# A change to a kernel

A Trainium2 kernel in raw Bass. Each change is traced through the code before it is run; then its result is given, and at the end why.

## The inputs

From the reference program:

~~~python
kernel_name = 'mk_perceiver_d2_seqx_r4_b472a0'
~~~

The reference program's inputs, by name, type and shape:

~~~text
x: float32 [1, 128, 256]
ctx_512: float32 [1, 12544, 128]
L0_xattn_Wq: float32 [256, 256]
L0_xattn_bq: float32 [256]
L0_xattn_Wk: float32 [128, 256]
L0_xattn_bk: float32 [256]
L0_xattn_Wv: float32 [128, 256]
L0_xattn_bv: float32 [256]
L0_xattn_Wo: float32 [256, 256]
L0_xattn_bo: float32 [256]
L0_attn_Wq: float32 [256, 1024]
L0_attn_Wk: float32 [256, 1024]
L0_attn_Wv: float32 [256, 1024]
L0_attn_Wo: float32 [1024, 256]
L0_attn_bo: float32 [256]
L0_ffn_ln_gamma: float32 [256]
L0_ffn_ln_beta: float32 [256]
L0_ffn_gate_w: float32 [8, 256]
L0_ffn_w1: float32 [8, 512, 256]
L0_ffn_w2: float32 [8, 256, 512]
L1_xattn_Wq: float32 [256, 256]
L1_xattn_Wkv: float32 [512, 128]
L1_xattn_Wo: float32 [256, 256]
L1_attn_Wq: float32 [256, 256]
L1_attn_Wk: float32 [256, 256]
L1_attn_Wv: float32 [256, 256]
L1_attn_Wu: float32 [256, 256]
L1_attn_Wo: float32 [256, 256]
L1_ffn_Wg: float32 [16, 256]
L1_ffn_We_gate: float32 [16, 128, 256]
L1_ffn_We_up: float32 [16, 128, 256]
L1_ffn_We_down: float32 [16, 256, 128]
L1_ffn_Ws_gate: float32 [512, 256]
L1_ffn_Ws_up: float32 [512, 256]
L1_ffn_Ws_down: float32 [256, 512]
L1_ffn_Wsg: float32 [1, 256]
~~~

## The kernel

This version passes the check below. Parts that the changes do not touch are left out, as marked.

~~~python
from contextlib import ExitStack
import concourse.bass as bass
import numpy as np
from concourse import mybir
F32 = mybir.dt.float32
BF16 = mybir.dt.bfloat16
ALU = mybir.AluOpType
ACT = mybir.ActivationFunctionType
AX = mybir.AxisListType
P = 128
D = 256
DC = D // P
CD = 128
KEYS = 12544
HEADS = 16
HD = D // HEADS
VW = HD + 1
TILES = KEYS // P
CHUNK = 1792
CHUNKS = KEYS // CHUNK
CT = CHUNK // P
UNIT = 448
UNITS = KEYS // UNIT
UPC = CHUNK // UNIT
GT = 7
GROUPS = TILES // GT
FIRST = CHUNKS + 1
GPC = CT // GT
GH = 8
BATCHES = 4
REST_SLOTS = 2
PREP = (("K", 0, 1), ("K", 1, 3), ("K", 2, 5), ("K", 3, 7), ("V", 0, 9), ("V", 1, 10), ("V", 2, 11), ("V", 3, 13))
FIRST_PREP = (("K", 0), ("K", 1), ("V", 0), ("K", 2), ("V", 1), ("K", 3), ("V", 2), ("V", 3))
V_TILES = ((0, 3), (3, 6), (6, 10), (10, 14))
V_BEFORE_MAX = 3
HALF_READ = 3
K_AT = {j: n for kind, n, j in PREP if kind == "K"}
V_AT = {j: n for kind, n, j in PREP if kind == "V"}
MAX_AHEAD = 6
EARLY = -(-MAX_AHEAD // UPC)
STACK = 6 * HD
QPART = (0, 0, 0, 1, 1, 2)
KROWS = ((0, 3), (48, 2), (80, 1))
SROWS = STACK + 3
LH, LD = 16, 64
LEPS = 1e-3
E0, F0 = 8, 512
E1, F1 = 16, 128
FS = 512
SLOTS1 = E1 + FS // F1
EPP = SLOTS1 // (GH // 2)
LN_EPS = 1e-5
_CONSTS = {"ident": P, "causal": P, "numsel": 2 * P - HD, "densel": 2 * P - HD, "blockdiag": P,
           "rev0": E0, "rev1": E1, "onecol": 31, "spread": LH * LD}
def _const_at(name):
    at = 0
    for n, w in _CONSTS.items():
        if n == name:
            return at, at + w
        at += w
# ... lines 61 to 63 left out
    def put(name, a):
        lo, hi = _const_at(name)
        out[:, lo:hi] = a
# ... lines 67 to 78 left out
def program(nc, a, out):
    ctx = ExitStack()
    with ctx:
        def sb(name, shape, dt=F32):
            return ctx.enter_context(nc.sbuf_tensor(name, shape, dt))
        sems = {}
        def sem(name):
            if name not in sems:
                sems[name] = ctx.enter_context(nc.semaphore(name))
            return sems[name]
        k_scratch = nc.dram_tensor("k_scratch", [2, HEADS, 3, HD, KEYS], BF16, kind="Internal").ap()
        v_scratch = nc.dram_tensor("v_scratch", [2 * HEADS, P, TILES * VW], F32, kind="Internal").ap()
        q_scratch = nc.dram_tensor("q_scratch", [2, 3, D, P], BF16, kind="Internal").ap()
        consts = sb("consts", [P, sum(_CONSTS.values())])
        def const(name):
            lo, hi = _const_at(name)
            return consts[:, lo:hi]
        ident, causal, blockdiag = const("ident"), const("causal"), const("blockdiag")
        numsel, densel, onecol, spread = const("numsel"), const("densel"), const("onecol"), const("spread")
# ... lines 98 to 103 left out
        wo = sb("wo", [P, 2, DC, D])
# ... lines 105 to 107 left out
        xs = sb("xs", [P, 7, D])
        xb = sb("xb", [P, 2, D])
# ... lines 110 to 113 left out
        attnT = sb("attnT", [P, DC, P])
        rden = sb("rden", [P, DC, P])
# ... lines 116 to 133 left out
        w2 = region_w[:, 0:32 * D].rearrange("p (f c) -> p f c", f=32)
# ... lines 135 to 137 left out
        o_heads = sb("o_heads", [P, HEADS, P])
        PARTS = CHUNK * 3 // 2
        VRING = GH * CT * VW
# ... lines 141 to 160 left out
        q2T = linq[:, 0:2, :]
        kvu = o_heads[:, 0:6, :].rearrange("p a b -> p (a b)")
        kvm = linq[:, 2:4, :]
        o2 = linq[:, 4:6, :].rearrange("p a b -> p (a b)")
        o2sq = linq[:, 6:8, :].rearrange("p a b -> p (a b)")
        o2T = link[:, 0:2, :]
        h1T = vbuf[:, :, :].rearrange("p a b -> p (a b)")[:, 0:20 * P].rearrange("p (e n) -> p e n", e=20)
        acc = link[:, 0:8, :].rearrange("p a b -> p (a b)").rearrange("p (s c) -> p s c", s=4)
        silu_g = probs[:, :, 0:4 * P]
        psum = ctx.enter_context(nc.psum_tensor("psum", [P, 8, 512], F32))
        bank = [psum[:, b, :] for b in range(8)]
        s_slots = [psum[:, 0:2, :].rearrange("p a b -> p (a b)"), psum[:, 2:4, :].rearrange("p a b -> p (a b)")]
        o_bank = bank[4]
        x_bank = bank[5]
        a_banks = [bank[6], bank[7]]
        block = ctx.enter_context(nc.Block())
        KREST_AHEAD, VBATCH_AHEAD = 2, BATCHES
        REDUCED_AHEAD = 2
        SPLIT_AHEAD = REST_SLOTS
        STORED_K, STORED_V = 16 * GH, 16
        def prep_use(p, c):
            return FIRST // 2 + CHUNKS * p + c - FIRST
        def halves(eng, layer, pair):
            for half in range(2):
                p = (2 * layer + half + 1) % 4
                some = lambda c: c if p else None
                first = half * (GH // 2)
                with eng.Fori(first, first + GH // 2 - 1) as i:
                    c = 2 * (i - first) + p % 2
                    pair(i, False, p, (some(c), some(c + 1)))
                pair(first + GH // 2 - 1, half == 1, p, (None if p % 2 else some(CHUNKS - 1), None))
        def batch_tiles(m):
            return range(*V_TILES[m])
        def once(eng, name, *pairs):
            for dst, src in pairs:
                eng.dma_start(dst, src).then_inc(sem(name), 16)
            return 16 * len(pairs)
        on_all = lambda v: v.rearrange("(a n) -> a n", a=1).broadcast_to([P, v.shape[0]])
        def vcols(buf, t):
            return vbuf[:, buf, t * VW:t * VW + 32]
        def stack(eng, layer, h, buf, cols, name):
            for row, parts in KROWS:
                rows = parts * HD
                eng.dma_start(kstack[row:row + rows, buf, cols],
                              k_scratch[layer, bass.ds(h, 1)].rearrange("a s d k -> (a s d) k")[0:rows, cols])\
                    .then_inc(sem(name), 16)
        @block.sync
        def _(sp):
# ... lines 209 to 211 left out
            def load_ctx(c, buf, half):
                at = half * (CHUNK // 2)
                sp.dma_start(ctx_buf[buf][:, at:at + CHUNK // 2],
                             a["ctxT"][:, bass.ds(c * CHUNK + at, CHUNK // 2)])\
                    .then_inc(sem(f"ctx_loaded{buf}_{half}"), 16)
            def store_k(p, c, g, buf):
                sp.wait_ge(sem("k_unit_split"), SPLIT_AHEAD + UPC * (g + 1))
                for h in range(GH):
                    sp.dma_start(k_scratch[p // 2, GH * (p % 2) + h, :, :, bass.ds(c * CHUNK, CHUNK)]
                                 .rearrange("s d k -> d s k"), k_parts[buf][h * HD:(h + 1) * HD])\
                        .then_inc(sem(f"k_stored{buf}"), 16)
            def store_v(p, c, g, buf):
                sp.wait_ge(sem("v_batch_done"), VBATCH_AHEAD + BATCHES * (g + 1))
                sp.dma_start(v_scratch[GH * p:GH * (p + 1), :, bass.ds(c * CT * VW, CT * VW)]
                             .rearrange("h p n -> p h n"),
                             v_ring[buf].rearrange("p h t c -> p h (t c)")).then_inc(sem(f"v_stored{buf}"), 16)
# ... lines 228 to 235 left out
            def stack_q(layer):
                sp.wait_ge(sem("q_split"), layer + 1)
                for g in range(DC):
                    sp.dma_start(q_scratch[layer, :, g * P:(g + 1) * P, :].rearrange("s r n -> r s n"), qp[:, g])\
                        .then_inc(sem("q_stored"), 16)
                sp.wait_ge(sem("q_stored"), 16 * DC * (layer + 1))
                for b, s in enumerate(QPART):
                    sp.dma_start(qstack[b * HD:(b + 1) * HD, :, :],
                                 q_scratch[layer, s].rearrange("(h d) n -> d h n", d=HD))\
                        .then_inc(sem("q_stacked"), 16)
            def after_chunk(p, c, g, buf, ahead=None):
                if ahead is not None:
                    sp.wait_ge(sem("v_in_psum"), BATCHES * (g + 1))
                    for half in range(2):
                        load_ctx(c + ahead, buf, half)
                store_k(p, c, g, buf)
                store_v(p, c, g, buf)
# ... lines 253 to 259 left out
            def load_k(layer, h, buf, c):
                stack(sp, layer, h, buf, slice(c * CHUNK, (c + 1) * CHUNK), f"k_loaded{buf}_{c}")
            def load_v(layer, h, buf):
                sp.dma_start(vbuf[:, buf, 0:TILES * VW],
                             v_scratch[bass.ds(layer * HEADS + h, 1)].rearrange("a p n -> p (a n)"))\
                    .then_inc(sem(f"v_loaded{buf}"), 16)
            def load_ones(buf):
                sp.dma_start(kstack[STACK:SROWS, buf, :], a["ones"]).then_inc(sem(f"ones_loaded{buf}"), 16)
            def second_stack_start(layer):
                for c in range(EARLY):
                    load_k(layer, 1, 1, c)
            after_chunk(0, CHUNKS - 1, CHUNKS - 1, 0, 2)
            sp.wait_ge(sem("v_in_psum"), BATCHES * FIRST)
            second_stack_start(0)
            for buf, uses in ((0, FIRST // 2), (1, FIRST // 2 - 1)):
# ... lines 275 to 279 left out
            def attention_loads(layer):
# ... lines 281 to 286 left out
                else:
                    store_v(3, 0, 3 * CHUNKS, 0)
                    store_k(3, 0, 3 * CHUNKS, 0)
                    sp.wait_ge(sem("k_in_psum"), UPC * (3 * CHUNKS + 1))
                    sp.wait_ge(sem("v_in_psum"), BATCHES * (3 * CHUNKS + 1))
                    for half in range(2):
                        load_ctx(1, 0, half)
# ... lines 294 to 304 left out
                def head(h, par, more, p, c, new_piece, extra=None):
                    g = CHUNKS * (p or 0) + c if p else None
                    for cc in range(CHUNKS):
                        if more:
                            sp.wait_ge(sem("scores_done"), (base + h) * GROUPS + GPC * (cc + 1))
                            if new_piece:
                                sp.wait_ge(sem("k_stored0"), STORED_K * (prep_use(new_piece, cc) + 2))
# ... lines 312 to 314 left out
                        if p and cc == 5 and not (isinstance(c, int) and c == CHUNKS - 1):
                            sp.wait_ge(sem("v_in_psum"), BATCHES * g + HALF_READ)
                            load_ctx(c + 1, 0, 0)
                        if extra and cc == 5:
                            extra()
                    if p:
                        if not (isinstance(c, int) and c == CHUNKS - 1):
                            sp.wait_ge(sem("v_in_psum"), BATCHES * (g + 1))
                            load_ctx(c + 1, 0, 1)
                        store_v(p, c, g, 0)
                    if more:
                        sp.wait_ge(sem("head_done"), base + h + 1)
                        if new_piece:
                            sp.wait_ge(sem("v_stored0"), STORED_V * (prep_use(new_piece, CHUNKS) + 1))
                        load_v(layer, h + 2, par)
                for half in range(2):
# ... lines 331 to 334 left out
                        def lin_in():
                            cols = bass.ds(n * (3072 // 4), 3072 // 4)
                            once(sp, "lin_weights_loaded",
                                 (lin_w[:, :, cols], a["lin_w"].rearrange("(k p) n -> p k n", p=P)[:, :, cols]))
                        def lin_out():
                            once(sp, "lin_weights_loaded",
                                 (lin_wo[:, bass.ds(2 * n, 2), :],
                                  a["lin_wo"].rearrange("(f p) c -> p f c", p=P)[:, bass.ds(2 * n, 2), :]))
                        def experts_in():
                            cols = bass.ds(n * EPP * P, EPP * P)
                            for s in range(2):
                                once(sp, "experts_loaded",
                                     (we_in[:, :, s, cols], a["we_in"][:, s, cols].rearrange("(k p) f -> p k f", p=P)))
                        def experts_out():
                            once(sp, "experts_loaded",
                                 (we_out[:, bass.ds(n * EPP, EPP), :],
                                  a["we_out"].rearrange("(e p) c -> p e c", p=P)[:, bass.ds(n * EPP, EPP), :]))
# ... lines 352 to 364 left out
                    head(2 * i, 0, half == 0, None if p % 2 else p, CHUNKS - 1, new_piece, beside[0])
                    if layer == 0 and half == 1:
                        sp.wait_ge(sem("k_stored0"), STORED_K * (prep_use(2, CHUNKS) + 1))
                        sp.wait_ge(sem("v_stored0"), STORED_V * (prep_use(2, CHUNKS) + 1))
                        once(sp, "w1_loaded", (w1[:, :, :], a["w1"].rearrange("(k p) n -> p k n", p=P)))
                    head(2 * i + 1, 1, half == 0, None, 0, new_piece, beside[1])
                    if layer == 1 and half == 0:
                        for part in range(2):
                            sp.wait_ge(sem(f"ctx_loaded0_{part}"), 16 * (prep_use(3, CHUNKS) + 1))
                        once(sp, "lin2_weights_loaded",
                             (w_q2, a["w_q2"].rearrange("(k p) n -> p k n", p=P)),
                             (w_o2, a["w_o2"].rearrange("(k p) n -> p k n", p=P)))
            attention_loads(0)
            sp.wait_ge(sem("head_done"), HEADS)
            load_ones(0)
            for c in range(CHUNKS):
                load_k(1, 0, 0, c)
            second_stack_start(1)
            w2_rows = a["w2"].rearrange("(f p) c -> p f c", p=P)
            sp.wait_ge(sem("lin_v_in_psum"), 2)
            once(sp, "w2_loaded", (w2[:, 0:24, :], w2_rows[:, 0:24, :]))
            sp.wait_ge(sem("block_out"), 2)
            once(sp, "w2_loaded", (w2[:, 24:32, :], w2_rows[:, 24:32, :]))
            for h in range(2):
                load_v(1, h, h)
            sp.wait_ge(sem("h0_in_psum"), E0)
            for half in range(2):
                load_ctx(0, 0, half)
            sp.wait_ge(sem("expert_in_psum"), E0)
            load_ones(1)
            stack_q(1)
            attention_loads(1)
            sp.wait_ge(sem("out_ready"), 1)
            sp.dma_start(out, xs[:, 6, :]).then_inc(sem("out_stored"), 16)
            sp.wait_ge(sem("out_stored"), 16)
        @block.tensor
        def _(pe):
            mm, tr = pe.matmul, pe.transpose
            def transpose_xhat(k, src, slot, b):
                for c in range(DC):
                    ins = tr(bank[b][:, c * P:(c + 1) * P], src[:, c * P:(c + 1) * P], ident)
                ins.then_inc(sem("xhatT_in_psum"), 1)
            def project_q(layer, par, b):
                for g in range(DC):
                    for c in range(DC):
                        ins = mm(bank[b][:, g * P:(g + 1) * P], wq[:, layer, c, g * P:(g + 1) * P],
                                 xhatT[:, par, c, :], start=(c == 0), stop=(c == DC - 1))
                ins.then_inc(sem("q_in_psum"), 1)
            pe.wait_ge(sem("kv_weights_loaded"), 64)
            def k_unit(p, buf, n, b):
                mm(b[:, 0:UNIT], wk[:, p * P:(p + 1) * P], ctx_buf[buf][:, n * UNIT:(n + 1) * UNIT],
                   start=True, stop=True).then_inc(sem("k_in_psum"), 1)
            def v_batch(p, buf, m, b):
                for k, t in enumerate(batch_tiles(m)):
                    ins = mm(b[:, k * P:(k + 1) * P], ctx_buf[buf][:, t * P:(t + 1) * P], wv[:, p * P:(p + 1) * P],
                             start=True, stop=True)
                ins.then_inc(sem("v_in_psum"), 1)
            def max_matmul(n, a_, qh, keys):
                pe.wait_ge(sem("unit_reduced"), REDUCED_AHEAD + n - 1)
                mm(a_banks[a_ % 2][:, 0:UNIT], qstack[0:STACK, bass.ds(qh, 1), :], keys, start=True, stop=True)\
                    .then_inc(sem("unit_in_psum"), 1)
            def first_stack_units(c, par, uses):
                pe.wait_ge(sem("q_stacked"), 96)
                pe.wait_ge(sem(f"first_stack_loaded{par}"), 48 * (uses + 1))
                for n in range(UPC):
                    max_matmul(UPC * c + n, n, 0, kstack[0:STACK, 0, bass.ds(c * CHUNK + n * UNIT, UNIT)])
            def first_prep(c, use, buf, stack=True, p=0):
                for kind, n in FIRST_PREP:
                    if kind == "K":
                        if n % 2 == 0:
                            pe.wait_ge(sem(f"ctx_loaded{buf}_{n // 2}"), 16 * (use + 1))
                        pe.wait_ge(sem("k_rest_done"), UPC * c + n + 1)
                        k_unit(p, buf, n, bank[n % 2])
                    else:
                        if stack and n == BATCHES - 1:
                            first_stack_units(c - 2, buf, use - 1)
                        pe.wait_ge(sem("v_batch_done"), BATCHES * c + n + 1)
                        v_batch(p, buf, n, bank[2 + n])
            first_prep(0, 0, 0, stack=False)
# ... lines 444 to 456 left out
            def chunk_before_layer1():
                g = 3 * CHUNKS
                for half in range(2):
                    pe.wait_ge(sem(f"ctx_loaded0_{half}"), 16 * (prep_use(3, 0) + 1))
                for m in range(BATCHES):
                    v_batch(3, 0, m, bank[4 + m])
                for n in range(UPC):
                    pe.wait_ge(sem("k_rest_done"), UPC * g + n + 1)
                    k_unit(3, 0, n, bank[2 + n % 2])
            def attention(layer):
                base = layer * HEADS
                def max_unit(h, par, a_, loads=None):
                    n = (base + h) * UNITS + a_
                    if a_ % UPC == 0:
                        pe.wait_ge(sem(f"k_loaded{par}_{a_ // UPC}"),
                                   48 * (layer * (HEADS // 2) + loads + (1 if par else 0)))
                    max_matmul(n, a_, h, kstack[0:STACK, par, a_ * UNIT:(a_ + 1) * UNIT])
                def max_row(h, par):
                    pe.wait_ge(sem("negmax_split"), base + h + 1)
                    tr(x_bank[96:99, 0:P // 2].bitcast(BF16), negparts[:, par, :], identb[:, :])\
                        .then_inc(sem("negmax_in_psum"), 1)
                def prep_beside(p, c, j):
                    g = CHUNKS * p + c
                    for at, (kind, n, beside) in enumerate(PREP):
                        if beside != j:
                            continue
                        if kind == "K" and n % 2 == 0:
                            pe.wait_ge(sem(f"ctx_loaded0_{n // 2}"), 16 * (prep_use(p, c) + 1))
                        if at == 0:
                            pe.wait_ge(sem("v_batch_done"), VBATCH_AHEAD + BATCHES * g)
                        elif PREP[at - 1][0] == "K":
                            pe.wait_ge(sem("k_rest_done"), KREST_AHEAD + UPC * g + PREP[at - 1][1] + 1)
                        else:
                            pe.wait_ge(sem("v_batch_done"), VBATCH_AHEAD + BATCHES * g + PREP[at - 1][1] + 1)
                        if kind == "K":
                            k_unit(p, 0, n, x_bank)
                        else:
                            v_batch(p, 0, n, x_bank)
                def scores(h, par, j):
                    if j == 0:
                        pe.wait_ge(sem("qstack_max_ready"), base + h + 1)
                        pe.wait_ge(sem(f"ones_loaded{par}"), 16 * (layer + 1))
                    for t in range(GT):
                        key = (j * GT + t) * P
                        ins = mm(s_slots[j % 2][:, t * P:(t + 1) * P], kstack[0:SROWS, par, key:key + P],
                                 qstack[0:SROWS, bass.ds(h, 1), :], start=True, stop=True)
                    ins.then_inc(sem("scores_done"), 1)
                def values(h, par, j, loads):
                    pe.wait_ge(sem("exp_done"), (base + h) * GROUPS + j + 1)
                    if j == 0:
                        pe.wait_ge(sem("o_copied"), base + h + 1)
                        pe.wait_ge(sem(f"v_loaded{par}"), 16 * (layer * (HEADS // 2) + loads + 1))
                        pe.wait_ge(sem("vbuf_padded"), layer + 1)
                    for t in range(GT):
                        tile, g = j * GT + t, (j * GT + t) % 4
                        ins = mm(o_bank[32 * g:32 * g + 32, 0:P], vcols(par, tile),
                                 probs[:, j % 2, t * P:(t + 1) * P], start=(tile < 4), stop=(tile >= TILES - 4))
                    if j == GROUPS - 1:
                        ins.then_inc(sem("head_done"), 1)
                pe.wait_ge(sem("k_rest_done"), KREST_AHEAD + UPC * (CHUNKS * (2 * layer + 1) + 1))
                pe.wait_ge(sem("v_batch_done"), VBATCH_AHEAD + BATCHES * (CHUNKS * (2 * layer + 1) + 1))
                pe.wait_ge(sem("q_stacked"), 96 * (layer + 1))
                if layer == 1:
# ... lines 520 to 525 left out
                def pair(i, last, p, chunks):
                    for par in range(2):
                        h = 2 * i + par
                        end = last and par == 1
                        for j in range(GROUPS):
                            if j == GROUPS - 2 and not end:
                                if chunks[par] is not None:
                                    pe.wait_ge(sem("v_batch_done"),
                                               VBATCH_AHEAD + BATCHES * (CHUNKS * p + chunks[par]) + V_BEFORE_MAX)
                                max_row(h + 1, 1 - par)
                            if j < GROUPS - 1:
                                scores(h, par, j + 1)
                            elif not end:
                                scores(h + 1, 1 - par, 0)
                            def unit(a_):
                                if a_ < UNITS and not end:
                                    max_unit(h + 1, 1 - par, a_, i + par)
                                elif a_ >= UNITS and not last:
                                    max_unit(h + 2, par, a_ - UNITS, i + 1)
                            unit(2 * j + MAX_AHEAD)
                            if chunks[par] is not None:
                                prep_beside(p, chunks[par], j)
                            unit(2 * j + 1 + MAX_AHEAD)
                            values(h, par, j, i)
                halves(pe, layer, pair)
                for g in range(DC):
                    for hh in range(8):
                        h = 8 * g + hh
                        pe.wait_ge(sem("o_copied"), 1 + base + h + 1)
                        lo = P - HD - HD * hh
                        mm(bank[g][:, 0:P], numsel[:, lo:lo + P], o_heads[:, h, :], start=(hh == 0), stop=(hh == 7))
                    for hh in range(8):
                        lo = P - HD - HD * hh
                        ins = mm(bank[2 + g][:, 0:P], densel[:, lo:lo + P], o_heads[:, 8 * g + hh, :],
                                 start=(hh == 0), stop=(hh == 7))
                    ins.then_inc(sem("o_gathered"), 1)
                pe.wait_ge(sem("attnT_ready"), layer + 1)
                pe.wait_ge(sem("mid_weights_loaded"), 16 * 11)
                for g in range(DC):
                    ins = mm(bank[6][:, 0:D], attnT[:, g, :], wo[:, layer, g, :], start=(g == 0), stop=(g == DC - 1))
                ins.then_inc(sem("block_out"), 1)
            def normed(k, b):
                pe.wait_ge(sem("xhat_ready"), k + 1 if k < 3 else k)
                transpose_xhat(k, xhat, 0, b)
            pe.wait_ge(sem("identb_ready"), 1)
            attention(0)
            normed(1, 0)
            pe.wait_ge(sem("lin_weights_loaded"), 32 * (GH // 2))
            pe.wait_ge(sem("xhatT_ready"), 2)
            for m in range(2):
                for f in range(8):
                    for c in range(DC):
                        ins = mm(bank[1 + 2 * m + f // 4][:, (f % 4) * P:(f % 4 + 1) * P],
                                 lin_w[:, c, 1024 * m + f * P:1024 * m + (f + 1) * P], xhatT[:, 1, c, :],
                                 start=(c == 0), stop=(c == DC - 1))
# ... lines 581 to 618 left out
            def expert_in0(e):
                b = 1 + e % 2
                if e >= 2:
                    pe.wait_ge(sem("h0_ready"), e - 1)
                for f in range(4):
                    for c in range(DC):
                        at = e * F0 + f * P
                        ins = mm(bank[b][:, f * P:(f + 1) * P], w1[:, c, at:at + P], xhatT[:, 0, c, :],
                                 start=(c == 0), stop=(c == DC - 1))
                ins.then_inc(sem("h0_in_psum"), 1)
            def gate_logits(w, n, b, par):
                for c in range(DC):
                    ins = mm(bank[b][:, 0:n], xhatT[:, par, c, :], w[:, c, :], start=(c == 0), stop=(c == DC - 1))
                ins.then_inc(sem("logits_in_psum"), 1)
            expert_in0(0)
            expert_in0(1)
            pe.wait_ge(sem("rn_ready"), 1)
            transpose_xhat(3, rn, 0, 3)
            pe.wait_ge(sem("xhatT_ready"), 4)
            gate_logits(gate0, E0, 0, 1)
            pe.wait_ge(sem("w2_loaded"), 32)
            for e in range(E0):
                if e >= 1 and e + 1 < E0:
                    expert_in0(e + 1)
                b = 4 + e % 4
                if e >= 4:
                    pe.wait_ge(sem("expert_mixed"), e - 3)
                pe.wait_ge(sem("h0_ready"), e + 1)
                for f in range(4):
                    ins = mm(bank[b][:, 0:D], h0T[:, 4 * e + f, :], w2[:, 4 * e + f, :], start=(f == 0), stop=(f == 3))
                ins.then_inc(sem("expert_in_psum"), 1)
            normed(4, 0)
            pe.wait_ge(sem("xhatT_ready"), 5)
            project_q(1, 0, 1)
            pe.wait_ge(sem("expert_mixed"), E0)
            chunk_before_layer1()
            attention(1)
            normed(5, 0)
# ... lines 657 to 690 left out
            def experts_in(r):
                if r >= 2:
                    pe.wait_ge(sem("h1_ready"), r - 1)
                for s in range(2):
                    for f in range(4):
                        for c in range(DC):
                            at = (4 * r + f) * P
                            ins = mm(bank[1 + 2 * (r % 2) + s][:, f * P:(f + 1) * P], we_in[:, c, s, at:at + P],
                                     xhatT[:, 0, c, :], start=(c == 0), stop=(c == DC - 1))
                    ins.then_inc(sem("gate_in_psum" if s == 0 else "up_in_psum"), 1)
            def experts_out(r):
                pe.wait_ge(sem("h1_ready"), r + 1)
# ... lines 703 to 722 left out
        def _(act):
            def std(k):
                act.wait_ge(sem("var_ready"), k + 1)
                act.activation(small[:, 10:11], small[:, 8:9], ACT.Sqrt).then_inc(sem("std_ready"), 1)
# ... lines 727 to 731 left out
            def first_part(p, g, use, buf, n, b):
                if n == 0:
                    act.wait_ge(sem(f"k_stored{buf}"), STORED_K * (use + 1))
                act.wait_ge(sem("k_in_psum"), UPC * g + n + 1)
                act.activation(k_parts[buf][:, 0, n * UNIT:(n + 1) * UNIT], b[:, 0:UNIT],
                               ACT.Identity, bias=bk[:, p:p + 1]).then_inc(sem("k1_done"), 1)
            def second_part(g, buf, n):
                act.wait_ge(sem("k_rest_done"), KREST_AHEAD + UPC * g + n + 1)
                act.activation(k_parts[buf][:, 1, n * UNIT:(n + 1) * UNIT], k_rest[:, n % REST_SLOTS, :], ACT.Copy)\
                    .then_inc(sem("k2_done"), 1)
            def two_parts(p, g, use, buf, banks):
                for n in range(UPC):
                    first_part(p, g, use, buf, n, banks[n % 2])
                    if n:
                        second_part(g, buf, n - 1)
                second_part(g, buf, UPC - 1)
            def first_stack(c, par, uses):
                act.wait_ge(sem(f"k_stored{par}"), STORED_K * (uses + 1))
                stack(act, 0, 0, 0, bass.ds(c * CHUNK, CHUNK), f"first_stack_loaded{par}")
            def first_prep(c, use, buf, p=0):
                two_parts(p, c, use, buf, bank[0:2])
                first_stack(c - 1, 1 - buf, use + buf)
# ... lines 754 to 760 left out
            def attention(layer):
                base = layer * HEADS
                def exp_group(h, j):
                    act.wait_ge(sem("scores_done"), (base + h) * GROUPS + j + 1)
                    act.activation(probs[:, j % 2, :], s_slots[j % 2][:, 0:GT * P], ACT.Exp)\
                        .then_inc(sem("exp_done"), 1)
                def put_max(h, par):
                    act.wait_ge(sem("negmax_in_psum"), base + h + 1)
                    act.activation(qstack[96:99, bass.ds(h, 1), :],
                                   x_bank[96:99, 0:P // 2].bitcast(BF16), ACT.Copy)\
                        .then_inc(sem("qstack_max_ready"), 1)
                def copy_out(h, par):
                    act.wait_ge(sem("head_done"), base + h + 1)
                    if layer == 0:
                        act.wait_ge(sem("v_stored1"), STORED_V * (FIRST // 2 + 1))
                    ins = act.activation(o_heads[:, bass.ds(h, 1), :], o_bank[:, 0:P], ACT.Copy)
                    ins.then_inc(sem("o_copied"), 1)
                if layer == 0:
                    act.sem_inc(sem("o_copied"), 1)
                if layer == 1:
                    two_parts(3, 3 * CHUNKS, prep_use(3, 0), 0, bank[2:4])
                act.wait_ge(sem("q_stacked"), 96 * (layer + 1))
                put_max(0, 0)
                def pair(i, last, p, chunks):
                    for par in range(2):
                        h = 2 * i + par
                        for j in range(1, GROUPS):
                            exp_group(h, j)
                            if j - 1 in K_AT and chunks[par] is not None:
                                c = chunks[par]
                                first_part(p, CHUNKS * p + c, prep_use(p, c), 0, K_AT[j - 1], x_bank)
                            if j == GROUPS - 2 and not (last and par == 1):
                                put_max(h + 1, 1 - par)
                        if not (last and par == 1):
                            exp_group(h + 1, 0)
                        copy_out(h, par)
                exp_group(0, 0)
                halves(act, layer, pair)
# ... lines 799 to 834 left out
        def _(pool):
            def cast(dst, src):
                return pool.tensor_tensor(dst, src, unity[:, :].broadcast_to(list(src.shape)), ALU.mult)
            pool.memset(unity[:, :], 1.0).then_inc(sem("unity_ready"), 1)
            pool.wait_ge(sem("unity_ready"), 1)
            def split_unit(g, buf, n, both=True):
                cols = slice(n * UNIT, (n + 1) * UNIT)
                rest = k_rest[:, n % REST_SLOTS, :]
                if both:
                    pool.wait_ge(sem("k_rest_done"), KREST_AHEAD + UPC * g + n + 1)
                    cast(k_parts[buf][:, 1, cols], rest).then_inc(sem("k2_done"), 1)
                pool.wait_ge(sem("k2_done"), UPC * g + n + 1)
                pool.tensor_tensor(k_parts[buf][:, 2, cols], rest, k_parts[buf][:, 1, cols], ALU.subtract)\
                    .then_inc(sem("k_unit_split"), 1)
# ... lines 849 to 853 left out
            def split_max(h, par, layer):
                n = layer * HEADS + h
                pool.wait_ge(sem("negmax_ready"), n + 1)
                cast(negparts[:, par, 0:1], negmax[:, par]).then_inc(sem("split_step"), 1)
                pool.wait_ge(sem("split_step"), 3 * n + 1)
                pool.tensor_tensor(negrest[:, par], negmax[:, par], negparts[:, par, 0:1], ALU.subtract)\
                    .then_inc(sem("split_step"), 1)
                pool.wait_ge(sem("split_step"), 3 * n + 2)
                cast(negparts[:, par, 1:2], negrest[:, par]).then_inc(sem("split_step"), 1)
                pool.wait_ge(sem("split_step"), 3 * n + 3)
                pool.tensor_tensor(negparts[:, par, 2:3], negrest[:, par], negparts[:, par, 1:2], ALU.subtract)\
                    .then_inc(sem("negmax_split"), 1)
# ... lines 866 to 869 left out
                def pair(i, last, p, chunks):
                    for par in range(2):
                        if chunks[par] is not None:
                            for n in range(UPC):
                                split_unit(CHUNKS * p + chunks[par], 0, n)
                        if not (last and par == 1):
                            split_max(2 * i + par + 1, 1 - par, layer)
                halves(pool, layer, pair)
        @block.vector
        def _(dve):
            steps = [0]
            def after(ins):
                ins.then_inc(sem("dve_step"), 1)
                steps[0] += 1
                dve.wait_ge(sem("dve_step"), steps[0])
            def stats(k, src):
                after(dve.bn_stats(small[:, 0:6], src))
                after(dve.bn_aggr(small[:, 6:8], small[:, 0:6]))
                dve.tensor_scalar(small[:, 8:9], small[:, 7:8], LN_EPS, None, ALU.add)\
                    .then_inc(sem("var_ready"), 1)
                dve.wait_ge(sem("std_ready"), k + 1)
                after(dve.reciprocal(small[:, 11:12], small[:, 10:11]))
            def layernorm(k, src):
                stats(k, src)
                dve.tensor_scalar(xhat[:, :], src, small[:, 6:7], small[:, 11:12], ALU.subtract, ALU.mult)\
                    .then_inc(sem("xhat_ready"), 1)
            def copy_xhatT(k, par, b):
                dve.wait_ge(sem("xhatT_in_psum"), k + 1)
                dve.tensor_copy(xhatT[:, par].rearrange("p c n -> p (c n)"), bank[b][:, 0:D])\
                    .then_inc(sem("xhatT_ready"), 1)
            def split_q(layer, b):
                dve.wait_ge(sem("q_in_psum"), layer + 1)
                for g in range(DC):
                    src = bank[b][:, g * P:(g + 1) * P]
                    if layer == 0:
                        ins = dve.tensor_scalar(qf[:, g, :], src, bq[:, g:g + 1], HD ** -0.5, ALU.add, ALU.mult)
                    else:
                        ins = dve.tensor_scalar(qf[:, g, :], src, HD ** -0.5, None, ALU.mult)
                after(ins)
                if layer == 1:
                    dve.wait_ge(sem("q_stored"), 16 * DC)
                after(dve.tensor_copy(qp[:, :, 0, :], qf[:, :, :]))
                after(dve.tensor_tensor(qr[:, :, :], qf[:, :, :], qp[:, :, 0, :], ALU.subtract))
                after(dve.tensor_copy(qp[:, :, 1, :], qr[:, :, :]))
                dve.tensor_tensor(qp[:, :, 2, :], qr[:, :, :], qp[:, :, 1, :], ALU.subtract)\
                    .then_inc(sem("q_split"), 1)
# ... lines 916 to 922 left out
            dve.sem_inc(sem("unit_reduced"), REDUCED_AHEAD)
            dve.sem_inc(sem("k_rest_done"), KREST_AHEAD)
            dve.sem_inc(sem("v_batch_done"), VBATCH_AHEAD)
# ... lines 926 to 928 left out
            def k_remainder(p, g, buf, n, b):
                dve.wait_ge(sem("k_unit_split"), UPC * g + n + 1)
                dve.wait_ge(sem("k1_done"), UPC * g + n + 1)
                dve.scalar_tensor_tensor(k_rest[:, n % REST_SLOTS, :], b[:, 0:UNIT], bk[:, p:p + 1],
                                         k_parts[buf][:, 0, n * UNIT:(n + 1) * UNIT],
                                         ALU.add, ALU.subtract).then_inc(sem("k_rest_done"), 1)
            def v_to_ring(p, g, use, buf, m, b):
                if m == 0:
                    dve.wait_ge(sem(f"v_stored{buf}"), STORED_V * (use + 1))
                tiles = batch_tiles(m)
                nt = len(tiles)
                dve.wait_ge(sem("v_in_psum"), BATCHES * g + m + 1)
                dve.tensor_tensor(
                    v_ring[buf][:, :, tiles[0]:tiles[0] + nt, 0:HD].rearrange("p h t d -> p t h d"),
                    b[:, 0:nt * P].rearrange("p (t h d) -> p t h d", h=GH, d=HD),
                    bv[:, p * P:(p + 1) * P].rearrange("p (a h d) -> p a h d", a=1, d=HD)
                    .broadcast_to([P, nt, GH, HD]), ALU.add).then_inc(sem("v_batch_done"), 1)
            def reduce_scores(n, par, u, b):
                dve.wait_ge(sem("unit_in_psum"), n + 1)
                dve.tensor_reduce(maxima[:, par, bass.ds(u, 1)], b[:, 0:UNIT], AX.X, ALU.max)\
                    .then_inc(sem("unit_reduced"), 1)
            def reduce_first_stack(c):
                for n in range(UPC):
                    reduce_scores(UPC * c + n, 0, UPC * c + n, a_banks[n % 2])
            def first_prep(c, use, buf, stack=True, p=0):
                for kind, n in FIRST_PREP:
                    if kind == "K":
                        k_remainder(p, c, buf, n, bank[n % 2])
                    else:
                        if stack and n == BATCHES - 1:
                            reduce_first_stack(c - 2)
                        v_to_ring(p, c, use, buf, n, bank[2 + n])
# ... lines 961 to 972 left out
            def chunk_before_layer1():
                for m in range(BATCHES):
                    v_to_ring(3, 3 * CHUNKS, prep_use(3, 0), 0, m, bank[4 + m])
                for n in range(UPC):
                    k_remainder(3, 3 * CHUNKS, 0, n, bank[2 + n % 2])
            def attention(layer):
                base = layer * HEADS
                def reduce_unit(h, par, u):
                    n = (base + h) * UNITS + u
                    reduce_scores(n, par, u, a_banks[u % 2])
                    if u == UNITS - 1:
                        dve.wait_ge(sem("unit_reduced"), REDUCED_AHEAD + n + 1)
                        dve.tensor_reduce(negmax[:, par], maxima[:, par], AX.X, ALU.max, negate=True)\
                            .then_inc(sem("negmax_ready"), 1)
                if layer == 1:
                    chunk_before_layer1()
                for u in range(UNITS - UPC if layer == 0 else 0, UNITS):
                    reduce_unit(0, 0, u)
                for u in range(MAX_AHEAD):
                    reduce_unit(1, 1, u)
                def pair(i, last, p, chunks):
                    for par in range(2):
                        h = 2 * i + par
                        for j in range(GROUPS):
                            for q in (2 * j, 2 * j + 1):
                                u = q + MAX_AHEAD
                                if u < UNITS and not (last and par == 1):
                                    reduce_unit(h + 1, 1 - par, u)
                                elif u >= UNITS and not last:
                                    reduce_unit(h + 2, par, u - UNITS)
                                if chunks[par] is None:
                                    continue
                                c = chunks[par]
                                if q % 2 and j in K_AT:
                                    k_remainder(p, CHUNKS * p + c, 0, K_AT[j], x_bank)
                                if q % 2 == 0 and j in V_AT:
                                    v_to_ring(p, CHUNKS * p + c, prep_use(p, c), 0, V_AT[j], x_bank)
                halves(dve, layer, pair)
                dve.wait_ge(sem("o_gathered"), 2 * layer + 2)
                after(dve.reciprocal(rden[:, :, :], psum[:, 2:4, 0:P]))
                dve.tensor_tensor(attnT[:, :, :], psum[:, 0:2, 0:P], rden[:, :, :], ALU.mult)\
                    .then_inc(sem("attnT_ready"), 1)
            def add_block(k, b, res, dst):
                dve.wait_ge(sem("block_out"), k)
                after(dve.tensor_tensor(dst, bank[b][:, 0:D], res, ALU.add))
            attention(0)
            dve.wait_ge(sem("mid_weights_loaded"), 16 * 11)
            after(dve.tensor_tensor(xb[:, 0, :], xs[:, 0, :], bias_rows[:, 0, :], ALU.add))
            add_block(1, 6, xb[:, 0, :], xs[:, 1, :])
            layernorm(1, xs[:, 1, :])
            dve.tensor_tensor(xb[:, 1, :], xs[:, 1, :], bias_rows[:, 1, :], ALU.add).then_inc(sem("xb_ready"), 1)
            copy_xhatT(1, 1, 0)
            for n in range(4):
                dve.wait_ge(sem("lin_qk_in_psum"), n + 1)
                dst = (linq, link)[n // 2][:, 4 * (n % 2):4 * (n % 2) + 4, :]
                dve.tensor_scalar(dst, bank[1 + n].rearrange("p (f n) -> p f n", f=4), 0.0, LEPS, ALU.max, ALU.add)\
                    .then_inc(sem("lin_qk_ready"), 1)
            by_parity = lin_aT.rearrange("p (f r) n -> p r f n", r=2)
            for f in range(2):
                dve.wait_ge(sem("lin_scores_in_psum"), f + 1)
                for r in range(2):
                    dve.tensor_tensor(by_parity[:, r, 4 * f:4 * f + 4, :],
                                      bank[1 + 2 * r + f].rearrange("p (f n) -> p f n", f=4),
                                      causal.rearrange("p (a n) -> p a n", a=1).broadcast_to([P, 4, P]), ALU.mult)\
                        .then_inc(sem("lin_aT_ready"), 1)
            dve.wait_ge(sem("lin_sums_in_psum"), 1)
            dve.reciprocal(lin_rd, bank[0][0:LH, 0:P]).then_inc(sem("lin_rsum_ready"), 1)
            dve.wait_ge(sem("lin_av_in_psum"), 1)
            for f in range(2):
                dve.wait_ge(sem("lin_spread_ready"), f + 1)
                dve.tensor_tensor(lin_oT[:, 4 * f:4 * f + 4, :], bank[5 + f].rearrange("p (f n) -> p f n", f=4),
                                  linq[:, 4 * f:4 * f + 4, :], ALU.mult).then_inc(sem("lin_oT_ready"), 1)
            dve.wait_ge(sem("xb_ready"), 1)
            add_block(2, 7, xb[:, 1, :], xs[:, 2, :])
# ... lines 1047 to 1069 left out
            def mix(n, e, b, res, dst):
                dve.wait_ge(sem("expert_in_psum"), n + 1)
                dve.scalar_tensor_tensor(dst, bank[b][:, 0:D], gates[:, 6, e:e + 1], res, ALU.mult, ALU.add)\
                    .then_inc(sem("expert_mixed"), 1)
                dve.wait_ge(sem("expert_mixed"), n + 1)
            layernorm(2, xs[:, 2, :])
            copy_xhatT(2, 0, 0)
            dve.wait_ge(sem("xhat_ready"), 3)
            stats(3, xhat[:, :])
            after(dve.tensor_scalar(rn[:, :], xhat[:, :], small[:, 6:7], small[:, 11:12], ALU.subtract, ALU.mult))
            after(dve.tensor_tensor(rn[:, :], rn[:, :], bias_rows[:, 2, :], ALU.mult))
            dve.tensor_tensor(rn[:, :], rn[:, :], bias_rows[:, 3, :], ALU.add).then_inc(sem("rn_ready"), 1)
            copy_xhatT(3, 1, 3)
            mixture_weights(0, 0, E0, const("rev0"), False)
            for e in range(E0):
                mix(e, e, 4 + e % 4, xs[:, 2, :] if e == 0 else acc[:, (e - 1) % 2, :],
                    xs[:, 3, :] if e == E0 - 1 else acc[:, e % 2, :])
            dve.memset(vbuf[:, :, TILES * VW:], 0.0).then_inc(sem("vbuf_padded"), 1)
            after(dve.memset(v_ring[0][:, :, :, HD:VW].rearrange("p h t c -> p (h t c)"), 1.0))
            layernorm(4, xs[:, 3, :])
            copy_xhatT(4, 0, 0)
            split_q(1, 1)
            attention(1)
            add_block(3, 6, xs[:, 3, :], xs[:, 4, :])
            layernorm(5, xs[:, 4, :])
            copy_xhatT(5, 1, 0)
            dve.wait_ge(sem("kvu_in_psum"), 1)
            dve.tensor_scalar(kvu[:, 0:D], bank[2][:, 0:D], 0.0, HD ** -0.5, ALU.max, ALU.mult)\
                .then_inc(sem("kv2_ready"), 1)
            dve.tensor_copy(kvu[:, D:2 * D], bank[2][:, D:2 * D]).then_inc(sem("kv2_ready"), 1)
            dve.wait_ge(sem("q2_in_psum"), 1)
            dve.tensor_scalar(q2T, bank[1][:, 0:D].rearrange("p (g n) -> p g n", g=DC), 0.0, HD ** -0.5,
                              ALU.max, ALU.mult).then_inc(sem("q2_ready"), 1)
            dve.wait_ge(sem("kv_outer_in_psum"), 1)
            for g in range(DC):
                dve.tensor_tensor(kvm[:, g, :], bank[4 + g][:, 0:P], blockdiag, ALU.mult).then_inc(sem("kvm_ready"), 1)
            dve.wait_ge(sem("o2_in_psum"), 1)
            raw = acc[:, 2, :]
            after(dve.tensor_copy(raw, bank[7][:, 0:D]))
            after(dve.scalar_tensor_tensor(o2sq, raw, 1.0 / HD, raw, ALU.mult, ALU.mult))
            dve.tensor_reduce(small[:, 40:56], o2sq.rearrange("p (h d) -> p h d", d=HD), AX.X, ALU.add)\
                .then_inc(sem("o2_sumsq_ready"), 1)
            dve.wait_ge(sem("o2_norm_ready"), 1)
# ... lines 1113 to 1117 left out
            dve.wait_ge(sem("u2_ready"), 1)
            dve.tensor_tensor(o2, o2, kvu[:, 2 * D:3 * D], ALU.mult).then_inc(sem("o2_ready"), 1)
            dve.wait_ge(sem("o2T_in_psum"), 1)
            dve.tensor_copy(o2T.rearrange("p c n -> p (c n)"), bank[0][:, 0:D]).then_inc(sem("o2T_ready"), 1)
# ... lines 1122 to 1125 left out
            def gated(r):
                dve.wait_ge(sem("silu_done"), r + 1)
                dve.wait_ge(sem("up_in_psum"), r + 1)
                dve.tensor_tensor(h1T[:, 4 * r:4 * r + 4, :], silu_g[:, r % 2, :].rearrange("p (f n) -> p f n", f=4),
                                  bank[2 + 2 * (r % 2)].rearrange("p (f n) -> p f n", f=4), ALU.mult)\
                    .then_inc(sem("h1_ready"), 1)
# ... lines 1132 to 1138 left out
            dve.scalar_tensor_tensor(xs[:, 6, :], bank[7][:, 0:D], small[:, 14:15], acc[:, (E1 - 1) % 2, :],
                                     ALU.mult, ALU.add).then_inc(sem("out_ready"), 1)
def kernel(**inputs):
    import concourse.bacc as bacc
# ... lines 1143 to 1167 left out
    for name, x in arrays.items():
# ... lines 1169 to 1171 left out
        t = nc.dram_tensor(f"in_{name}", x.shape, mybir.dt.from_np(x.dtype), kind="ExternalInput").ap()
        aps[name] = t.bitcast(BF16) if name == "ones" else t
    out = nc.dram_tensor("out", (P, D), F32, kind="ExternalOutput").ap()
# ... lines 1175 to 1178 left out
~~~

## The check

Each version is built for the chip and then run in the instruction-level simulator with its race detector on. The run must end, and the outputs must be finite and agree with the reference within bounds. A version can fail by a data race, a semaphore race, a deadlock, NaN or inf, wrong values, a read of memory that it has not written, or a refusal by the build. The simulator fills memory that was never written with NaN and refuses most reads of bytes that still belong to an earlier tile.

## Change 1, to the kernel above

~~~diff
--- before.py
+++ after.py
@@ -31,6 +31,8 @@
 REST_SLOTS = 2
 PREP = (("K", 0, 1), ("K", 1, 3), ("K", 2, 5), ("K", 3, 7), ("V", 0, 9), ("V", 1, 10), ("V", 2, 11), ("V", 3, 13))
 FIRST_PREP = (("K", 0), ("K", 1), ("V", 0), ("K", 2), ("V", 1), ("K", 3), ("V", 2), ("V", 3))
+GATHERS = ([(h, den) for h in range(8) for den in (0, 1)] + [(h, 1) for h in range(8, HEADS - 1)]
+           + [(h, 0) for h in range(8, HEADS - 1)])
 V_TILES = ((0, 3), (3, 6), (6, 10), (10, 14))
 V_BEFORE_MAX = 3
 HALF_READ = 3
@@ -173,6 +175,7 @@
         o_bank = bank[4]
         x_bank = bank[5]
         a_banks = [bank[6], bank[7]]
+        num_banks, den_banks = (bank[6], bank[7]), (bank[7], bank[5])
         block = ctx.enter_context(nc.Block())
         KREST_AHEAD, VBATCH_AHEAD = 2, BATCHES
         REDUCED_AHEAD = 2
@@ -382,9 +385,9 @@
             second_stack_start(1)
             w2_rows = a["w2"].rearrange("(f p) c -> p f c", p=P)
             sp.wait_ge(sem("lin_v_in_psum"), 2)
-            once(sp, "w2_loaded", (w2[:, 0:24, :], w2_rows[:, 0:24, :]))
+            once(sp, "w2_start_loaded", (w2[:, 0:24, :], w2_rows[:, 0:24, :]))
             sp.wait_ge(sem("block_out"), 2)
-            once(sp, "w2_loaded", (w2[:, 24:32, :], w2_rows[:, 24:32, :]))
+            once(sp, "w2_end_loaded", (w2[:, 24:32, :], w2_rows[:, 24:32, :]))
             for h in range(2):
                 load_v(1, h, h)
             sp.wait_ge(sem("h0_in_psum"), E0)
@@ -547,21 +550,30 @@
                                 prep_beside(p, chunks[par], j)
                             unit(2 * j + 1 + MAX_AHEAD)
                             values(h, par, j, i)
+                            if end:
+                                n = len(GATHERS)
+                                for at in range(j * n // GROUPS, (j + 1) * n // GROUPS):
+                                    gather(*GATHERS[at])
+                def gather(h, den):
+                    g, hh = h // 8, h % 8
+                    if h == 0 and not den:
+                        pe.wait_ge(sem("mid_weights_loaded"), 16 * 11)
+                        pe.wait_ge(sem("unit_reduced"), REDUCED_AHEAD + (base + HEADS) * UNITS)
+                    if h == 8 and not den:
+                        pe.wait_ge(sem("attnT_ready"), DC * layer + 1)
+                    if h == 8 and den:
+                        pe.wait_ge(sem("v_batch_done"), VBATCH_AHEAD + BATCHES * CHUNKS * (3 + layer))
+                    pe.wait_ge(sem("o_copied"), 1 + base + h + 1)
+                    lo = P - HD - HD * hh
+                    ins = mm((den_banks if den else num_banks)[g][:, 0:P], (densel if den else numsel)[:, lo:lo + P],
+                             o_heads[:, h, :], start=(hh == 0), stop=(hh == 7))
+                    if den and hh == 7:
+                        ins.then_inc(sem("o_gathered"), 1)
                 halves(pe, layer, pair)
+                for den in range(2):
+                    gather(HEADS - 1, den)
                 for g in range(DC):
-                    for hh in range(8):
-                        h = 8 * g + hh
-                        pe.wait_ge(sem("o_copied"), 1 + base + h + 1)
-                        lo = P - HD - HD * hh
-                        mm(bank[g][:, 0:P], numsel[:, lo:lo + P], o_heads[:, h, :], start=(hh == 0), stop=(hh == 7))
-                    for hh in range(8):
-                        lo = P - HD - HD * hh
-                        ins = mm(bank[2 + g][:, 0:P], densel[:, lo:lo + P], o_heads[:, 8 * g + hh, :],
-                                 start=(hh == 0), stop=(hh == 7))
-                    ins.then_inc(sem("o_gathered"), 1)
-                pe.wait_ge(sem("attnT_ready"), layer + 1)
-                pe.wait_ge(sem("mid_weights_loaded"), 16 * 11)
-                for g in range(DC):
+                    pe.wait_ge(sem("attnT_ready"), DC * layer + g + 1)
                     ins = mm(bank[6][:, 0:D], attnT[:, g, :], wo[:, layer, g, :], start=(g == 0), stop=(g == DC - 1))
                 ins.then_inc(sem("block_out"), 1)
             def normed(k, b):
@@ -636,8 +648,9 @@
             transpose_xhat(3, rn, 0, 3)
             pe.wait_ge(sem("xhatT_ready"), 4)
             gate_logits(gate0, E0, 0, 1)
-            pe.wait_ge(sem("w2_loaded"), 32)
             for e in range(E0):
+                if e in (0, 6):
+                    pe.wait_ge(sem("w2_start_loaded" if e == 0 else "w2_end_loaded"), 16)
                 if e >= 1 and e + 1 < E0:
                     expert_in0(e + 1)
                 b = 4 + e % 4
@@ -1008,10 +1021,11 @@
                                 if q % 2 == 0 and j in V_AT:
                                     v_to_ring(p, CHUNKS * p + c, prep_use(p, c), 0, V_AT[j], x_bank)
                 halves(dve, layer, pair)
-                dve.wait_ge(sem("o_gathered"), 2 * layer + 2)
-                after(dve.reciprocal(rden[:, :, :], psum[:, 2:4, 0:P]))
-                dve.tensor_tensor(attnT[:, :, :], psum[:, 0:2, 0:P], rden[:, :, :], ALU.mult)\
-                    .then_inc(sem("attnT_ready"), 1)
+                for g in range(DC):
+                    dve.wait_ge(sem("o_gathered"), DC * layer + g + 1)
+                    after(dve.reciprocal(rden[:, g, :], den_banks[g][:, 0:P]))
+                    dve.tensor_tensor(attnT[:, g, :], num_banks[g][:, 0:P], rden[:, g, :], ALU.mult)\
+                        .then_inc(sem("attnT_ready"), 1)
             def add_block(k, b, res, dst):
                 dve.wait_ge(sem("block_out"), k)
                 after(dve.tensor_tensor(dst, bank[b][:, 0:D], res, ALU.add))
~~~

### Trace

1. The diff in order.
   - New list `GATHERS` of (h, den) pairs.
   - New names `num_banks` = (bank 6, bank 7) and `den_banks` = (bank 7, bank 5).
   - `w2_loaded` (32) becomes `w2_start_loaded` (16) and `w2_end_loaded` (16).
   - In PE `attention`, the gather matmuls leave banks 0-3 and run inside the last head's j loop, in banks 5, 6 and 7. They wait on `mid_weights_loaded`, `unit_reduced`, `attnT_ready`, `v_batch_done` and `o_copied`. Head 15 follows after `halves`, and the `wo` matmul waits per g.
   - PE waits for w2 at e = 0 and e = 6.
   - DVE forms `rden` and `attnT` per g; `attnT_ready` rises by 2 per layer instead of 1.

2. Length and coverage of `GATHERS`. There are 16 entries for h 0..7, then 7 den entries for h 8..14, then 7 num entries for h 8..14: n = 30. GROUPS = 98/7 = 14. j=0 covers 0..1, j=10 covers 21..22, j=11 covers 23..24, and j=13 covers 27..29. All 30 run once, and `gather(15, 0)` and `gather(15, 1)` run after `halves`. `end` is true only for the final `pair` call, which stands outside `Fori` with i = 7, so h is a plain integer there. `gather` is defined before `halves` calls `pair`, so the name resolves.

3. Are banks 6 and 7 still used for maxima in head 15? During `end`, `unit` issues nothing: the first branch has `not end`, the second `not last`. In head 14 the units of head 15 end at a_ = 27. The first gather waits `REDUCED_AHEAD + (base + HEADS) * UNITS`, which is 2 + 448 = 450 in layer 0 and 2 + 896 in layer 1. DVE starts the count at 2 and adds one per reduce; head 15 unit 27 has n = 447, so its increment gives 450. Every reader of banks 6 and 7 is finished by then. DVE issues that reduction during head 14 and needs nothing from head 15, so the wait ends.

4. Bank 5 is `x_bank`. Its last users in layer 0 are chunk 6 of p = 2 beside head 14, and the maximum row of head 15. The `(8, 1)` gather waits `VBATCH_AHEAD + BATCHES * CHUNKS * (3 + layer)`: 4 + 84 = 88 in layer 0. Batches are numbered by g = 7p + c, and p = 0, 1, 2 together make 84, the last being V 3 beside head 14 at j = 13. In layer 1, p = 3 adds 28, its chunk 0 coming from `chunk_before_layer1`, giving 116 as awaited. ACT's reads of K units precede `k_remainder` through `k1_done`. The row `x_bank[96:99]` is read by `put_max(15)`, and `scores(15, 0)` already waited `qstack_max_ready` for that head. All readers of bank 5 are behind the gather.

5. Accumulation flags. The Trainium skill's PSUM page says a `first_mm` matmul clears the bits of the whole bank in the quadrants it writes, so two open groups in one bank and quadrant that both use `first_mm` would lose sums. h 0..7 alternate num in bank 6 and den in bank 7: one group per bank. Den of h 8..15 is in bank 5. Num of h 8..15 starts in bank 7 only after den of g = 0 has stopped at h = 7. Interleaved `values` matmuls use bank 4 and scores use banks 0-3. No two groups share a bank.

6. Does num of g = 1 overwrite den of g = 0 in bank 7 before DVE reads it? `(8, 0)` is index 23, at j = 11, and waits `attnT_ready` >= 2*layer + 1. DVE gives that increment on the multiply after the reciprocal of bank 7, with `after` between them. DVE itself waits `o_gathered` >= 2*layer + 1, raised by `(7, 1)` at index 15, issued after `(7, 0)`. Matmuls complete in program order, so bank 6 is complete too. While DVE reads banks 6 and 7, PE writes only bank 5 and banks 0-4. The same bank is never touched by both engines.

7. Could that PE wait deadlock? DVE's path through head 15 is empty: no reduction with `last`, and `chunks[1]` is None. DVE's remaining work ends with V 3 of chunk 6, whose PE batch is issued in head 14. Its `v_stored0` dependency is on SP's earlier stores, which need earlier DVE and Pool work. DVE reaches `o_gathered` without any later PE instruction.

8. `o_copied` for the gathers. `values(15, 0)` already waits base + 16, and gather 14 needs 1 + base + 15 = base + 16: already met at j = 0. ACT's `copy_out(14)` follows `exp_group(15, 0)` and `head_done` of 14, both supplied before. Head 15 needs base + 17, from `copy_out(15)` after `head_done` on the last values matmul; PE issues it before `gather(15, ...)`. No cycle appears.

9. `mid_weights_loaded` moves earlier, before the first gather. The loading lines are left out. The printed SP lines after `attention_loads(0)` contain no such load, and for head 15 `more` is false and `p` is None, so printed SP code there does not wait for head 15. Nothing printed makes this wait circular.

10. DVE tail and `wo`. For g = 1, `o_gathered` >= 2*layer + 2 comes from `(15, 1)`, after `(15, 0)`; bank 5 and bank 7 hold finished sums. PE's `wo` matmul g = 0 waits `attnT_ready` >= 2*layer + 1 and starts in bank 6, already read by DVE; g = 1 waits 2*layer + 2. DVE reads 5 and 7 at that time, not 6. `rden` and `attnT` are their own allocations, so writing them early hits no alias. In layer 1 `attnT` is rewritten after `add_block(1, ...)` waited `block_out`, so the old read is done. Operands are legal: each DVE instruction has one PSUM input.

11. Banks freed earlier than before. Does `normed(1, 0)` into bank 0, or the linear block into banks 1-4, meet a lagging ACT read? The last `values` waited `exp_done` for every group, freeing banks 0-3. `gather(15)` waited `copy_out(15)`, freeing bank 4. Bank 5 and bank 7 are read before `attnT_ready` reaches 2, which PE awaited. All eight are ordered.

12. w2. The first DMA fills f 0..23, read by experts e = 0..5 as 4e + f up to 23. The second fills f 24..31, read by e = 6, 7. The waits stand at e = 0 and e = 6 before those reads, one DMA per semaphore, 16 each. `expert_in0` reads `w1` only. `block_out` >= 2 still guards the second load, and PE produced it before this loop.

13. Changed counts elsewhere: `attnT_ready` is now 2 per layer. Printed waiters are all converted; `o_gathered` stays 2 per layer. No printed line still waits `w2_loaded`. Left-out waiters cannot be judged.

14. Weighing: no fault found. The riskiest new access is the num write for h = 8 into bank 7, which held the first denominators; `pe.wait_ge(sem("attnT_ready"), DC * layer + 1)` closes it. Bank 5's preparation reads are closed by the `v_batch_done` count, its maximum row by `qstack_max_ready`. The forecast is that the version passes.

Verdict before the run: it passes the check (chance of passing: 88 in 100).

### Result

The version passed the check.

## Why change 1 passed

A near version failed with a data race:

~~~text
PsumBankConflict: PSUM bank conflict (core 0): PE WRITE(psum) and the earlier DVE READ(psum) both use PSUM bank 7, partitions 0-31, and nothing orders them: the earlier instruction is DVE instruction #651 and engine PE is only synchronized with DVE instructions through #649.
Prior Instruction I-11419 : DVE Reciprocal wait:S[o_gathered]>=1 out=[dt.float32@rden_set:[[256, 128], [1, 128]]] in=[dt.float32@psum_set+3584:[[4096, 128], [1, 128]]]  update:S[dve_step]++1
[cut]
~~~

From that version to this one (the hunks that bear on the fault; 3 others are left out):

~~~diff
--- before.py
+++ after.py
@@ -32,4 +32,6 @@
 PREP = (("K", 0, 1), ("K", 1, 3), ("K", 2, 5), ("K", 3, 7), ("V", 0, 9), ("V", 1, 10), ("V", 2, 11), ("V", 3, 13))
 FIRST_PREP = (("K", 0), ("K", 1), ("V", 0), ("K", 2), ("V", 1), ("K", 3), ("V", 2), ("V", 3))
+GATHERS = ([(h, den) for h in range(8) for den in (0, 1)] + [(h, 1) for h in range(8, HEADS - 1)]
+           + [(h, 0) for h in range(8, HEADS - 1)])
 V_TILES = ((0, 3), (3, 6), (6, 10), (10, 14))
 V_BEFORE_MAX = 3
@@ -174,4 +176,5 @@
         x_bank = bank[5]
         a_banks = [bank[6], bank[7]]
+        num_banks, den_banks = (bank[6], bank[7]), (bank[7], bank[5])
         block = ctx.enter_context(nc.Block())
         KREST_AHEAD, VBATCH_AHEAD = 2, BATCHES
@@ -549,7 +552,7 @@
                             values(h, par, j, i)
                             if end:
-                                n = 2 * (HEADS - 1)
+                                n = len(GATHERS)
                                 for at in range(j * n // GROUPS, (j + 1) * n // GROUPS):
-                                    gather(at // 2, at % 2)
+                                    gather(*GATHERS[at])
                 def gather(h, den):
                     g, hh = h // 8, h % 8
@@ -557,8 +560,11 @@
                         pe.wait_ge(sem("mid_weights_loaded"), 16 * 11)
                         pe.wait_ge(sem("unit_reduced"), REDUCED_AHEAD + (base + HEADS) * UNITS)
-                    if not den:
-                        pe.wait_ge(sem("o_copied"), 1 + base + h + 1)
+                    if h == 8 and not den:
+                        pe.wait_ge(sem("attnT_ready"), DC * layer + 1)
+                    if h == 8 and den:
+                        pe.wait_ge(sem("v_batch_done"), VBATCH_AHEAD + BATCHES * CHUNKS * (3 + layer))
+                    pe.wait_ge(sem("o_copied"), 1 + base + h + 1)
                     lo = P - HD - HD * hh
-                    ins = mm(a_banks[den][:, g * P:(g + 1) * P], (densel if den else numsel)[:, lo:lo + P],
+                    ins = mm((den_banks if den else num_banks)[g][:, 0:P], (densel if den else numsel)[:, lo:lo + P],
                              o_heads[:, h, :], start=(hh == 0), stop=(hh == 7))
                     if den and hh == 7:
@@ -1017,8 +1023,7 @@
                 halves(dve, layer, pair)
                 for g in range(DC):
-                    cols = slice(g * P, (g + 1) * P)
                     dve.wait_ge(sem("o_gathered"), DC * layer + g + 1)
-                    after(dve.reciprocal(rden[:, g, :], a_banks[1][:, cols]))
-                    dve.tensor_tensor(attnT[:, g, :], a_banks[0][:, cols], rden[:, g, :], ALU.mult)\
+                    after(dve.reciprocal(rden[:, g, :], den_banks[g][:, 0:P]))
+                    dve.tensor_tensor(attnT[:, g, :], num_banks[g][:, 0:P], rden[:, g, :], ALU.mult)\
                         .then_inc(sem("attnT_ready"), 1)
             def add_block(k, b, res, dst):
~~~

The easiest place to break is bank 7. It holds the first denominators (`den_banks[0]`) and then the second numerators (`num_banks[1]`). Before the first of those numerators, PE runs `if h == 8 and not den:` / `pe.wait_ge(sem("attnT_ready"), DC * layer + 1)`. DVE raises that count with the multiply that follows `after(dve.reciprocal(rden[:, g, :], den_banks[g][:, 0:P]))`, so both reads of group 0 are done.

The second denominators, issued while DVE may still be reading, go to bank 5. The `v_batch_done` wait covers bank 5's last preparation reads (88 in layer 0, 116 in layer 1).

The near version put both halves' denominators in `a_banks[1]`, in different columns, with no wait at head 8 for DVE's reads (only `o_copied`, before the numerator). Its message names DVE's `Reciprocal` after `o_gathered>=1` on bank 7, and a PE write ordered only through DVE #649, not #651. The write is likely the first `densel` matmul of head 8, into columns 128 to 255.

The deciding rule is in the message and in the Trainium skill's PSUM page: two engines must be ordered per bank and quadrant, and disjoint columns do not help. The page also says that such a pair collides on a chip when the two accesses happen at the same time; not run there.

The trace in hindsight. The forecast was right, decided by step 6: the `attnT_ready` wait separates DVE's bank 7 read from the new write; step 4 closes bank 5.

Step 5, "No two groups share a bank", is false: `values` keeps four groups open in bank 4, safe because each has its own quadrant, and bank 7 holds two groups in turn.

Step 7, "ends with V 3 of chunk 6", holds for layer 0 only; layer 1's last pair gets `(None, None)`.

Step 12, "reads `w1` only", is false: `expert_in0` also reads `xhatT`; neither is `w2`.

Steps 9 and 13 rested partly on left-out lines, as did step 12 for the second `block_out` increment. The pass settles for this check that the earlier `mid_weights_loaded` wait ends and that no unseen waiter broke.

To carry over. When matmuls are moved so that a second accumulation group starts while another engine reads the first, check that the new group is in a different PSUM bank or quadrant, or waits for that read; different columns of the same bank and quadrant are not enough.
